# A change to a kernel

A Trainium2 kernel in raw Bass. Each change is traced through the code before it is run; then its result is given, and at the end why.

## The inputs

From the reference program:

~~~python
kernel_name = 'mk_macaron_d1_jaxref_r4_9f8d67'
~~~

The reference program's inputs, by name, type and shape:

~~~text
L0_attn_x: float32 [1, 4096, 256]
L0_attn_Wq: float32 [256, 256]
L0_attn_bq: float32 [256]
L0_attn_Wk: float32 [256, 256]
L0_attn_bk: float32 [256]
L0_attn_Wv: float32 [256, 256]
L0_attn_bv: float32 [256]
L0_attn_Wo: float32 [256, 256]
L0_attn_bo: float32 [256]
L0_ffn_router_weight: float32 [256, 8]
L0_ffn_gate_up_proj: float32 [8, 256, 512]
L0_ffn_gate_up_proj_bias: float32 [8, 512]
L0_ffn_down_proj: float32 [8, 256, 256]
L0_ffn_down_proj_bias: float32 [8, 256]
~~~

## The kernel

This version passes the check below. Parts that the changes do not touch are left out, as marked.

~~~python
from contextlib import ExitStack
import concourse.bass as bass
from concourse import mybir
ALU = mybir.AluOpType
ACT = mybir.ActivationFunctionType
AX = mybir.AxisListType
F32 = mybir.dt.float32
F32R = mybir.dt.float32r
BF16 = mybir.dt.bfloat16
I32 = mybir.dt.int32
U32 = mybir.dt.uint32
P = 128
T, H = 4096, 256
NT = T // P
NG = NT // 2
KC = H // P
E, I = 8, 256
F = 2 * I
TOPK = 2
HEADS, HD = 16, 16
ROT = 5
NQ = TOPK * NT
NS = T * TOPK // P + E
NP = NS // 2
FULL = T * TOPK // P + E - 1
RING = 4
QC = 8
QK = QC // 2
# ... lines 29 to 34 stand in the diff
MASKED = -3.0e38
SKIP = 16384.0
WEIGHTS_AT = {2: 0, 5: 1, 8: 2, 11: 3, 14: 4}
LOADS_AT = {5: 2, 8: 3, 11: 4, 14: 5}
C_ID, C_UP, C_BLK = 0, P, 2 * P
C_COS = 3 * P
C_SIN = C_COS + NT
C_P = C_SIN + NT * ROT
C_EPS = C_P + 2
C_E = C_EPS + 1
NCONST = C_E + E
NB = H
Q32, Q64 = 32, 64
WORK = 8192
def halves(s):
    return min(2, FULL - 2 * s) if isinstance(s, int) else 2
def turned(s):
    return s + 2
def evicted(s, u):
    return s + 1 if isinstance(s, int) and s < NP - 3 else NP - 3 + 2 * (s - NP + 3) + u + 1
def wait(eng, sem, n):
    if not (isinstance(n, int) and n <= 0):
        eng.wait_ge(sem, n)
def repeat(eng, count, body):
    body(0)
    with eng.Fori(1, count) as it:
        body(it)
def stages(eng, step):
    for g in range(4):
        step(g, g, 0)
    with eng.Fori(1, NG // 4 - 1) as it:
        for j in range(4):
            step(it * 4 + j, j, it)
    for g in range(NG - 4, NG):
        step(g, g % 4, g // 4)
class Steps:
    def __init__(self, eng, sem, passed):
        self.eng, self.sem, self.passed, self.n, self.done_in_body = eng, sem, passed, 0, 0
    def hold(self):
        self.eng.sem_inc(self.passed, 1)
    def mark(self, ins):
        self.n = self.n + 1
        self.done_in_body += 1
        ins.then_inc(self.sem, 1)
        return self.n
    def need(self, n):
        self.eng.wait_ge(self.sem, n)
    def done(self, ins):
        self.need(self.mark(ins))
    def stages(self, per, step):
        for g in range(4):
            step(g, g, 0)
        base = self.n
        with self.eng.Fori(1, NG // 4 - 1) as it:
            self.n, self.done_in_body = base + (it - 1) * per, 0
            for j in range(4):
                step(it * 4 + j, j, it)
            assert self.done_in_body == per, self.done_in_body
        self.n = base + (NG // 4 - 2) * per
        for g in range(NG - 4, NG):
            step(g, g % 4, g // 4)
    def loop(self, count, per, body):
        base = self.n
        body(0)
        with self.eng.Fori(1, count) as it:
            self.n, self.done_in_body = base + it * per, 0
            body(it)
            assert self.done_in_body == per, self.done_in_body
        self.n = base + count * per
def build(nc, x, Wq, bq, Wk, bk, Wv, bv, Wo, bo, Wr, Wup, bup, Wdn, bdn, consts, out):
    ctx = ExitStack()
    def sb(name, shape, dt):
        return ctx.enter_context(nc.sbuf_tensor(name, shape, dt))
    def sem(name):
        return ctx.enter_context(nc.semaphore(name))
    def scratch(name, shape, dt=F32):
        return nc.dram_tensor(name, shape, dt).ap()
    with ctx:
        xn_dram = [scratch(f"xn_dram{n}", [T, H]) for n in range(2)]
        y_dram = [scratch(f"y_dram{n}", [T * TOPK, H]) for n in range(2)]
        q_dram = scratch("q_dram", [P, NT, H])
        xs = sb("xs", [P, NT, H], F32)
        up_w = [sb(f"up_{h}", [P, KC, E, F], F32R) for h in ("hi", "lo")]
        dn_w = [sb(f"dn_{h}", [P, KC, E, H], F32R) for h in ("hi", "lo")]
        qk_w = [sb(f"qk_{h}", [P, KC, 2 * H], F32R) for h in ("hi", "lo")]
        wr = sb("wr", [P, KC, E], F32)
        biases = sb("biases", [P, NB], BF16)
        select = sb("select", [P, E + 1, P], BF16)
        first_row = sb("first_row", [P, 2, F], F32)
        up_bias = sb("up_bias", [1, 2, F], F32)
        xT = [sb(f"xT_{h}", [P, 2, 2, KC, P], F32R) for h in ("hi", "lo")]
        aT = [sb(f"aT_{h}", [P, 2, KC, P], F32R) for h in ("hi", "lo")]
        aT2 = [sb(f"aT2_{h}", [P, 2, KC, P], F32R) for h in ("hi", "lo")]
        cst = sb("cst", [P, NCONST], F32)
# ... lines 129 to 134 stand in the diff
        second = sb("second", [P, NS], F32)
        parity = sb("parity", [P, NS], U32)
        slot_gate = sb("slot_gate", [P, RING, 2], F32)
        gidx = sb("gidx", [P, NS], U32)
        sidx = sb("sidx", [P, NS], U32)
        expert = sb("expert", [1, NS], I32)
        name_col = sb("name_col", [P, E], F32)
        small = sb("small", [P, 48], F32)
        bst = sb("bst", [P, 2, 2, 6], F32)
        sbmv = sb("sbmv", [P, 8], F32)
        work = sb("work", [P, WORK], F32)
        ps = ctx.enter_context(nc.psum_tensor("ps", [P, 8, 512], F32))
        ident = cst[:, C_ID:C_ID + P]
        def area(at, *shape, dt=F32):
            n = 1
            for d in shape:
                n *= d
            words = n // 2 if dt is BF16 else n
            assert at + words <= WORK
            v = work[:, at:at + words]
            if dt is not F32:
                v = v.bitcast(dt)
            names = "abcd"[:len(shape)]
            if len(shape) == 1:
                return v
            return v.rearrange(f"p ({' '.join(names)}) -> p {' '.join(names)}",
                               **dict(zip(names[1:], shape[1:])))
        raw = area(3136, 2, 1536)
        iotaS = area(2048, P, 2, dt=BF16)
        iotaJ = area(7744, NS, 2, dt=BF16)
        span_mv = area(2560, 2, 8, 2)
        span_sd, span_inv, span_shift = [area(at, 2, 8) for at in (2592, 2608, 2624)]
        span_bst = area(2640, 8, 6)
        xn_f = [area(at, 2, H) for at in (0, 512, 6464, 7232)]
        qk_raw = area(7168, KC, 2 * H)
        xn_r = area(0, 2, 2, H)
        xTf = area(1024, 2, 2, KC, P)
        xg = area(0, RING, 2, H + 1)
        glu = area(2056, 2, 2, I)
        upv = area(3080, 2, I)
        act_v = area(3592, 2, 2, I)
        ysb = area(4616, RING, 2, H)
        aTb = [[t[:, :, :, :] for t in pair] for pair in (aT, aT2)]
        ybuf = area(0, 4, 2, TOPK, H)
        xn_a = area(2048, 4, 2, H)
        qk = area(4096, 2, 2, 2 * H)
        rotr = area(6144, 2, 2 * HEADS, ROT)
        roti = area(6464, 2, 2 * HEADS, ROT)
        wv = area(6784, KC, H)
        wo = area(7296, KC, H)
        gT = area(516, KC, H)
        sT = area(1284, KC, P)
        first_hot, second_hot = [area(at, NT, E, dt=BF16) for at in (2560, 2688)]
        hots = area(2560, 2, NT, E, dt=BF16)
# ... lines 189 to 195 stand in the diff
        iint = area(6208, 256, dt=I32)
        bstage = area(2304, NB)
        x_loaded = [sem(f"x_loaded{c}") for c in range(4)]
        consts_loaded = sem("consts_loaded")
        router_loaded = sem("router_loaded")
        out_w_loaded = sem("out_w_loaded")
        raw_loaded = [sem(f"raw_loaded{b}") for b in range(2)]
        raw_hi = sem("raw_hi")
        raw_lo = sem("raw_lo")
        folded = sem("folded")
        up_hi = sem("up_hi")
        qk_loaded, qk_folded, qk_hi, qk_lo = sem("qk_loaded"), sem("qk_folded"), sem("qk_hi"), sem("qk_lo")
        bias_in = sem("bias_in")
        bias_loaded = sem("bias_loaded")
        bias_split = sem("bias_split")
        first_tile_in = sem("first_tile_in")
        consts_made = sem("consts_made")
        iotas_made = sem("iotas_made")
        dve_step = sem("dve_step")
        pool_step = sem("pool_step")
        pool_passed = sem("pool_passed")
        dve_passed = sem("dve_passed")
        class Norm:
            def __init__(self, n):
                s = self.s = lambda name: sem(f"{name}{n}")
                self.var, self.sd, self.norm_in, self.xn = s("var"), s("sd"), s("norm_in"), s("xn")
                self.x_T, self.x_hi, self.x_lo = s("x_T"), s("x_hi"), s("x_lo")
        class Layer(Norm):
            def __init__(self, n):
                super().__init__(n)
                s = self.s
                self.xn_stored = [s(f"xn_stored_{j}") for j in range(2 if n else 4)]
                self.xn_T, self.xn_Tsb = s("xn_T"), s("xn_Tsb")
                self.logits, self.logit_sb = s("logits"), s("logit_sb")
                self.mask, self.prefix, self.gap, self.gated = s("mask"), s("prefix"), s("gap"), s("gated")
                self.gates_stored = s("gates_stored")
                self.hot_tile, self.hot, self.hot_hi = s("hot_tile"), s("hot"), s("hot_hi")
                self.name_col, self.names_T, self.names = s("name_col"), s("names_T"), s("names")
                self.hot_used, self.routed = s("hot_used"), s("routed")
                self.ones_in = s("ones_in")
                self.gathered = [s(f"gathered_{k}") for k in range(RING)]
                self.scattered = [s(f"scattered_{k}") for k in range(RING)]
                self.gu, self.glu, self.act = s("gu"), s("glu"), s("act")
                self.a_T, self.a_hi, self.a_lo = s("a_T"), s("a_hi"), s("a_lo")
                self.y_ps, self.y_sb = s("y_ps"), s("y_sb")
                self.y_loaded = [s(f"y_loaded_{j}") for j in range(4 if n else 2)]
                self.y_used = s("y_used")
        L = [Layer(0), Layer(1)]
        A = Norm(2)
        qk_ps, qk_sb, rot_parts, rot_done = sem("qk_ps"), sem("qk_sb"), sem("rot_parts"), sem("rot_done")
        rot_cos, g_used = sem("rot_cos"), sem("g_used")
        q_stored = [sem("q_stored_a"), sem("q_stored_b")]
        q_loaded = [sem(f"q_loaded_{j}") for j in range(4)]
        mid_pe, mid_dve, m_hi, m_lo = sem("mid_pe"), sem("mid_dve"), sem("m_hi"), sem("m_lo")
        q_T, q_hi, q_lo, o_ps, x_done = sem("q_T"), sem("q_hi"), sem("q_lo"), sem("o_ps"), sem("x_done")
        out_stored = sem("out_stored")
        block = ctx.enter_context(nc.Block())
        x_v = x.rearrange("b (p i) h -> p (b i) h", p=P)
        out_v = out.rearrange("b (p i) h -> p (b i) h", p=P)
        xn_v = [d.rearrange("(p i) h -> p i h", p=P) for d in xn_dram]
        y_v = [d.rearrange("(p i k) h -> p i k h", p=P, k=TOPK) for d in y_dram]
        def pair(v, g):
            return v[:, bass.ds(g * 2, 2)]
        def y_bank(s):
            return {NP - 3: 0, NP - 1: 1}.get(s, 7) if isinstance(s, int) else 7
        def hot(b):
            h, j, w = ((0, 512, 800), (6208, 6720, 1376))[b]
            return (area(h, QK, P, 2, dt=BF16), area(j, QK, NS, 2, dt=BF16),
                    area(w, 2, QK, NS * 2, dt=BF16).rearrange("p v k (j r) -> p v k j r", r=2))
        @block.sync
        def _(sp):
            sp.dma_start(cst[:, :], consts).then_inc(consts_loaded, 16)
            def load_x(c):
                sp.dma_start(xs[:, 8 * c:8 * c + 8, :], x_v[:, 8 * c:8 * c + 8, :]).then_inc(x_loaded[c], 16)
            load_x(0)
            load_x(1)
            def load_raw(e, b):
                sp.dma_start(raw[:, b, 0:KC * F].rearrange("p (c f) -> p c f", c=KC),
                             Wup[bass.ds(e, 1)].rearrange("a (c p) f -> p (a c) f", p=P)).then_inc(raw_loaded[b], 16)
                sp.dma_start(first_row[:, b, :], Wup[bass.ds(e, 1), 0:1, :].rearrange("a r f -> (a r) f").to_broadcast(
# ... lines 276 to 297 left out
            for w, w_bias, c in ((Wq, bq, 0), (Wk, bk, H)):
                load_folded(qk_raw[:, :, c:c + H], w, w_bias, qk_loaded)
                sp.dma_start(first_row[:, 0, c:c + H], w[0:1, :].to_broadcast([P, H])).then_inc(qk_loaded, 16)
            sp.dma_start(first_row[:, 1, 0:H], Wv[0:1, :].to_broadcast([P, H])).then_inc(qk_loaded, 16)
# ... lines 302 to 340 left out
        def _(pool):
# ... lines 342 to 402 left out
            def first_pass(g, j, it):
# ... lines 404 to 410 left out
                nc.gpsimd.tensor_tensor(i, i, roti, ALU.add).then_inc(rot_done, 1)
# ... lines 412 to 419 left out
        def _(act):
# ... lines 421 to 464 left out
            def logits_out(l, g, b):
                act.wait_ge(l.logits, g + 1)
                nc.scalar.activation(pair(logit, g), ps[:, 6 + b, 0:2 * E].rearrange("p (u e) -> p u e", u=2),
                                     ACT.Copy).then_inc(l.logit_sb, 1)
# ... lines 469 to 503 left out
            def gates(n):
                l = L[n]
                act.wait_ge(l.gap, 1)
                nc.scalar.activation(first_gate[:, :], small[:, 16:16 + NT], ACT.Sigmoid, scale=-1.0).then_inc(l.gated, 1)
# ... lines 508 to 664 left out
        def _(pe):
# ... lines 666 to 698 left out
            def route(l):
                pe.wait_ge(l.mask, 1)
                m, four = [t.rearrange("p i e -> p (i e)") for t in (both_hot[:, PAD:, :], four_hot)]
                nc.tensor.matmul(ps[:, 2, 0:(NT + 1) * E], upper[:, :], m, start=True, stop=False)
                for i in range(0, NT, 4):
                    ins = nc.tensor.matmul(ps[:, 2, (i + 1) * E:(NT + 1) * E], ones[:, :], four[:, 0:(NT - i) * E],
                                           start=False, stop=i == NT - 4)
# ... lines 706 to 875 left out
                    bias(o, E)
                    if u == 0:
                        pe.wait_ge(q_lo, g + 1)
                    for a in range(KC):
                        ins = product(o, xT[0][:, b, u, a, :], xT[1][:, b, u, a, :], qk_w[0][:, a, 0:H],
                                      qk_w[1][:, a, 0:H], a == KC - 1)
                ins.then_inc(o_ps, 1)
            pe.wait_ge(m_lo, 1)
            attend(0, 0)
            q_transpose(2, 2, 0)
            attend(1, 1)
            l = L[1]
            def second_pass(g, j, it):
                b, static = j % 2, isinstance(g, int)
                if not (static and g + 3 >= NG):
                    q_transpose(g + 3, (j + 3) % 4, it + (j + 3) // 4)
                if not (static and g + 2 >= NG):
                    attend(g + 2, b)
                xn_transpose(l, g, b)
                if not (static and g < 1):
                    logits(l, g - 1, 1 - b)
            stages(pe, second_pass)
            logits(l, NG - 1, 1)
            route(l)
            experts(l)
        @block.vector
        def _(dve):
            v = nc.vector
            st = Steps(dve, dve_step, dve_passed)
            dve.wait_ge(consts_loaded, 16)
            v.memset(ones[:, :], 1.0)
            v.tensor_copy(upper[:, :], cst[:, C_UP:C_UP + P]).then_inc(consts_made, 1)
            rows = small[:, 16:17 + E]
            not_first = small[:, 4:5]
            def make_select():
                st.done(v.tensor_tensor(rows, ident[:, 0:E + 1], ident[:, Q32:Q32 + E + 1], ALU.add))
                st.done(v.tensor_tensor(rows, rows, ident[:, Q64:Q64 + E + 1], ALU.add))
                st.done(v.tensor_copy(select[:, :, :], rows[:, :, None].to_broadcast([P, E + 1, P])))
                st.done(v.tensor_scalar(not_first, cst[:, C_P:C_P + 1], 1.0, -1.0, ALU.min, ALU.mult))
            def split_biases():
                dve.wait_ge(bias_loaded, 16 * 6)
                st.done(v.tensor_copy(biases[:, :], bstage))
                st.done(v.tensor_tensor(bstage, bstage, biases[:, :], ALU.subtract))
                for q in (Q32, Q64):
                    st.done(v.tensor_copy(biases[q:q + 32, :], bstage[q:q + 32]))
                st.done(v.tensor_tensor(bstage[Q64:Q64 + 32], bstage[Q64:Q64 + 32], biases[Q64:Q64 + 32, :], ALU.subtract))
                v.tensor_copy(biases[Q64:Q64 + 32, :], bstage[Q64:Q64 + 32]).then_inc(bias_split, 1)
            def fold(e, b, k):
                dve.wait_ge(raw_loaded[b], 64 * (k + 1))
                w = raw[:, b, 0:KC * F].rearrange("p (c f) -> p c f", c=KC)
                v.tensor_tensor(w, w, first_row[:, b, None, :].to_broadcast([P, KC, F]), ALU.subtract).then_inc(folded, 1)
            def fold_rows(w, row):
                v.tensor_tensor(w[:, 1, :], w[:, 1, :], row, ALU.subtract)
                return v.scalar_tensor_tensor(out=w[:, 0, :], in0=row, scalar=not_first, in1=w[:, 0, :],
                                              op0=ALU.mult, op1=ALU.add)
            mv = [[sbmv[:, 4 * b + 2 * u:4 * b + 2 * u + 2] for u in range(2)] for b in range(2)]
            def moment(b, c):
                return sbmv[:, 4 * b:4 * b + 4].rearrange("p (u c) -> p u c", c=2)[:, :, c]
            def moments(l, g, b):
                st.hold()
                for u in range(2):
                    ins = v.bn_stats(bst[:, b, u, :], xs[:, bass.ds(g * 2 + u, 1), :].rearrange("p a h -> p (a h)"))
                st.done(ins)
                st.hold()
                for u in range(2):
                    ins = v.bn_aggr(mv[b][u], bst[:, b, u, :])
                ins.then_inc(l.var, 1)
            def inverse(l, g, b):
                dve.wait_ge(l.sd, g + 1)
                return st.mark(v.reciprocal(small[:, 12 + 2 * b:14 + 2 * b], small[:, 8 + 2 * b:10 + 2 * b]))
            def normalise(l, dst, g, b, inverted):
                st.need(inverted)
                for u in range(2):
                    ins = v.tensor_scalar(dst[:, u, 0:H], xs[:, bass.ds(g * 2 + u, 1), :].rearrange("p a h -> p (a h)"),
                                          mv[b][u][:, 0:1], small[:, 12 + 2 * b + u:13 + 2 * b + u],
                                          ALU.subtract, ALU.mult)
                ins.then_inc(l.xn, 1)
            def scale_and_shift(l, g, b):
                wait(dve, l.xn, g - 1)
                st.need(inverse(l, g, b))
# ... lines 956 to 984 stand in the diff
                for t in range(8):
                    ins = v.bn_stats(span_bst[:, t, :], xs[:, 8 * c + t, :])
                st.done(ins)
                st.hold()
                for t in range(8):
                    ins = v.bn_aggr(span_mv[:, c % 2, t, :], span_bst[:, t, :])
                ins.then_inc(L[0].var, 1)
            def span_shifts(c):
                dve.wait_ge(L[0].sd, c + 1)
                wait(dve, L[0].xn, 4 * (c - 1))
                st.done(v.reciprocal(span_inv[:, c % 2, :], span_sd[:, c % 2, :]))
                v.scalar_tensor_tensor(out=span_shift[:, c % 2, :], in0=span_mv[:, c % 2, :, 0], scalar=-1.0,
                                       in1=span_inv[:, c % 2, :], op0=ALU.mult, op1=ALU.mult).then_inc(L[0].norm_in, 1)
            def fold_next(e):
                fold(e, e % 2, e // 2)
            make_select()
            span_moments(0)
            span_shifts(0)
            span_moments(1)
            fold_next(0)
            span_shifts(1)
            span_moments(2)
            fold_next(1)
            span_shifts(2)
            span_moments(3)
            fold_next(2)
            span_shifts(3)
            fold_next(3)
            fold_next(4)
            fold_next(5)
            def route(n):
                l = L[n]
                placed = area(1024, 2, NT, E)
                prod = area(1536, NT, E)
                pos = area(7136, NT, TOPK)
                by_128 = area(7200, NQ)
                posb = area(7328, 2, NQ, dt=BF16)
# ... lines 1022 to 1032 stand in the diff
                    dve.wait_ge(stored, 16 * (NG // len(l.xn_stored)))
                if n == 0:
                    fold(6, 0, 3)
                v.memset(tiles[:, :, 0:8], 0.0)
                dve.wait_ge(l.prefix, 1)
                st.done(v.tensor_scalar(by_tile_rows, ps[:, 2, NT * E:(NT + 1) * E], (P - 1) / 2, 1.0 / P, ALU.add,
                                        ALU.mult))
                st.done(v.tensor_scalar(tiles[:, 0, 8:16], by_tile_rows, ROUND, -ROUND, ALU.add, ALU.add))
                c = 0
                for d in (1, 2, 4):
                    st.done(v.tensor_tensor(tiles[:, 1 - c, 8:16], tiles[:, c, 8:16], tiles[:, c, 8 - d:16 - d],
                                            ALU.add))
                    c = 1 - c
                before = tiles[:, c, 7:15]
                st.done(v.scalar_tensor_tensor(out=prod, in0=before[:, None, :].to_broadcast([P, NT, E]), scalar=float(P),
                                               in1=ps[:, 2, 0:NT * E].rearrange("p (i e) -> p i e", e=E),
                                               op0=ALU.mult, op1=ALU.add))
                st.done(v.tensor_tensor(placed, hots, prod[:, None].to_broadcast([P, 2, NT, E]), ALU.mult))
                st.done(v.tensor_reduce(pos.rearrange("p i k -> p k i"), placed, AX.X, ALU.add))
                rows = pos.rearrange("p i k -> p (i k)")
                st.done(v.tensor_scalar(by_128, rows, -(P - 1) / 2, 1.0 / P, ALU.add, ALU.mult))
                st.done(v.tensor_scalar(posb[:, 0, :], by_128, ROUND, -ROUND, ALU.add, ALU.add))
                st.done(v.scalar_tensor_tensor(out=posb[:, 1, :], in0=posb[:, 0, :], scalar=-float(P), in1=rows,
                                               op0=ALU.mult, op1=ALU.add))
                st.done(v.tensor_scalar(name_col[:, 1:E], before[:, 1:E], 2.0, cst[:, C_P:C_P + 1], ALU.mult, ALU.is_le))
                v.tensor_reduce(name_col[:, 0:1], name_col[:, 1:E], AX.X, ALU.add).then_inc(l.name_col, 1)
                for ch in range(NQC):
                    if n == 0 and ch == 1:
                        fold(7, 1, 3)
                    if ch >= 2:
                        dve.wait_ge(l.hot_used, ch - 1)
                    hs, ht, values = hot(ch % 2)
                    def column(src, n):
                        return src[:, ch * QC:(ch + 1) * QC].rearrange("p (k r) -> p k r", r=2)[:, :, None, :].to_broadcast(
                            [P, QK, n, 2])
                    v.tensor_tensor(ht, iotaJ[:, None].to_broadcast([P, QK, NS, 2]), column(posb[:, 0, :], NS),
                                    ALU.is_equal).then_inc(l.hot_tile, 1)
                    v.tensor_tensor(hs, iotaS[:, None].to_broadcast([P, QK, P, 2]), column(posb[:, 1, :], P), ALU.is_equal)
                    dve.wait_ge(l.hot_tile, ch + 1)
                    v.tensor_tensor(values[:, 0], column(numbers[:, :], NS), ht, ALU.mult).then_inc(l.hot, 1)
                dve.wait_ge(l.hot_used, NQC)
                st.done(v.tensor_copy(nam[:, 1, :], ps[:, 3, 0:NS]))
                st.done(v.scalar_tensor_tensor(out=nam[:, 1, :], in0=ps[:, 3, NS:2 * NS], scalar=float(NQ // 2),
                                               in1=nam[:, 1, :], op0=ALU.mult, op1=ALU.add))
                st.done(v.tensor_scalar(gidx[:, :], nam[:, 1, :], -1.0, 0.0, ALU.add, ALU.max))
                st.done(v.tensor_single_scalar(gidx[:, :], gidx[:, :], 1, ALU.logical_shift_right))
                dve.wait_ge(l.names, 1)
                v.engine_nop().then_inc(l.routed, 1)
                st.done(v.tensor_scalar(nam[:, 0, :], nam[:, 1, :], 0.0, SKIP, ALU.is_equal, ALU.mult))
                st.done(v.scalar_tensor_tensor(out=sidx[:, :], in0=nam[:, 1, :], scalar=-1.0, in1=nam[:, 0, :],
                                               op0=ALU.add, op1=ALU.add))
                st.done(v.tensor_single_scalar(parity[:, :], sidx[:, :], 1, ALU.bitwise_and))
                st.done(v.tensor_copy(second[:, :], parity[:, :]))
                st.done(v.tensor_scalar(sign[:, :], second[:, :], -1.0, 0.5, ALU.mult, ALU.add))
                st.done(v.tensor_scalar(second[:, :], second[:, :], 0.5, None, ALU.mult))
                if n == 0:
                    split_biases()
            def experts(l):
                def gates_in(s, k):
                    for u in range(halves(s)):
                        v.scalar_tensor_tensor(out=slot_gate[:, k, u:u + 1], in0=xg[:, k, u, H:H + 1],
                                               scalar=sign[:, bass.ds(s * 2 + u, 1)],
                                               in1=second[:, bass.ds(s * 2 + u, 1)], op0=ALU.mult, op1=ALU.add)
                def x_lo_tile(b, u):
                    dve.wait_ge(l.x_hi, u + 1)
                    v.tensor_tensor(xT[1][:, b, u], ps[:, 5 * u, 0:KC * P].rearrange("p (c t) -> p c t", c=KC),
                                    xT[0][:, b, u].bitcast(F32), ALU.subtract).then_inc(l.x_lo, 1)
                def x_lo(s, b, k):
                    dve.wait_ge(l.x_hi, turned(s))
                    n = halves(s)
                    gates_in(s, k)
                    v.tensor_tensor(xT[1][:, b, 0:n],
                                    ps[:, b, :].rearrange("p (u c t) -> p u c t", u=2, c=KC)[:, 0:n],
                                    xT[0][:, b, 0:n].bitcast(F32), ALU.subtract).then_inc(l.x_lo, 1)
                def a_lo(s, b):
                    dve.wait_ge(l.a_hi, s + 1)
                    n = halves(s)
                    v.tensor_tensor(aTb[b][1][:, 0:n],
                                    ps[:, 6, :].rearrange("p (u c t) -> p u c t", u=2, c=KC)[:, 0:n],
                                    aTb[b][0][:, 0:n].bitcast(F32), ALU.subtract).then_inc(l.a_lo, 1)
# ... lines 1113 to 1154 left out
            def combine(l, g, j, k, between=None):
                dve.wait_ge(l.y_loaded[j], 16 * (k + 1))
                def add(c):
                    return v.tensor_tensor(pair(xs, g), pair(xs, g), ybuf[:, j, :, c, :], ALU.add)
                first = st.mark(add(0))
# ... lines 1160 to 1162 left out
                add(1).then_inc(l.y_used, 1)
# ... lines 1164 to 1169 left out
            def rotate(g, b):
# ... lines 1171 to 1173 left out
                sin = cst[:, bass.ds(g * 2 * ROT + C_SIN, 2 * ROT)].rearrange("p (u j) -> p u j", u=2)[
                    :, :, None, :].to_broadcast([P, 2, 2 * HEADS, ROT])
                v.tensor_tensor(rotr, w[:, :, :, 0:ROT, 1], sin, ALU.mult)
                v.tensor_tensor(roti, w[:, :, :, 0:ROT, 0], sin, ALU.mult).then_inc(rot_parts, 1)
            def rotate_whole(g, b):
# ... lines 1179 to 1182 left out
                sin = cst[:, bass.ds(g * 2 * ROT + C_SIN, 2 * ROT)].rearrange("p (u j) -> p u j", u=2)[
                    :, :, None, :].to_broadcast([P, 2, 2 * HEADS, ROT])
# ... lines 1185 to 1189 left out
                v.tensor_tensor(i, i, roti, ALU.add).then_inc(rot_done, 1)
# ... lines 1191 to 1220 left out
            v.tensor_tensor(sT, ps[:, 5, 0:KC * P].rearrange("p (a k) -> p a k", a=KC),
                            cst[:, None, C_BLK:C_BLK + P].to_broadcast([P, KC, P]), ALU.mult).then_inc(mid_dve, 1)
# ... lines 1223 to 1230 left out
            def add_out(g, b):
                dve.wait_ge(o_ps, g + 1)
                xr = pair(xs, g)
                v.tensor_tensor(xr, xr, ps[:, 4 + b, :].rearrange("p (u h) -> p u h", u=2), ALU.add).then_inc(x_done, 1)
# ... lines 1235 to 1261 left out
def constants():
# ... lines 1263 to 1271 left out
    c[:, C_COS:C_COS + NT] = np.cos(angles[:, 0]).reshape(P, NT)
    c[:, C_SIN:C_SIN + NT * ROT] = np.sin(angles).reshape(P, NT * ROT)
# ... lines 1274 to 1291 left out
~~~

## The check

Each version is built for the chip and then run in the instruction-level simulator with its race detector on. The run must end, and the outputs must be finite and agree with the reference within bounds. A version can fail by a data race, a semaphore race, a deadlock, NaN or inf, wrong values, a read of memory that it has not written, or a refusal by the build. The simulator fills memory that was never written with NaN and refuses most reads of bytes that still belong to an earlier tile.

## Change 1, to the kernel above

~~~diff
--- before.py
+++ after.py
@@ -29,6 +29,7 @@
 NQC = NQ // QC
 PAD = 2
 ROUND = 12582912.0
+EARLY = 28
 LIMIT, ALPHA = 7.0, 1.702
 EPS = 1e-5
 GLU_LIMIT = 6.9999536
@@ -129,6 +130,7 @@
         ones = sb("ones", [P, P], BF16)
         numbers = sb("numbers", [P, NQ], BF16)
         upper = sb("upper", [P, P], BF16)
+        ranks = sb("ranks", [P, 2, NT, E], F32)
         logit = sb("logit", [P, NT, E], F32)
         first_gate = sb("first_gate", [P, NT], F32)
         sign = sb("sign", [P, NS], F32)
@@ -189,7 +191,7 @@
         ahead = area(2816, 2 * (PAD + NT) + 1, E, dt=BF16)
         both_hot, two_hot = ahead[:, 0:PAD + NT + 1, :], ahead[:, PAD + NT + 1:, :]
         four_hot = area(1024, NT, E, dt=BF16)
-        equal, candidate = [area(at, NT, E) for at in (1536, 1792)]
+        equal, candidate = ranks[:, 0], ranks[:, 1]
         top = area(7040, 2, NT)
         pick = area(7104, NT)
         qin = area(3136, 4, 2, H)
@@ -956,29 +958,30 @@
                 v.scalar_tensor_tensor(out=small[:, 2 * b:2 + 2 * b], in0=moment(b, 0), scalar=-1.0,
                                        in1=small[:, 12 + 2 * b:14 + 2 * b], op0=ALU.mult,
                                        op1=ALU.mult).then_inc(l.norm_in, 1)
-            def select_tiles():
-                lo, n = 0, NT
+            def select_tiles(lo, n):
                 wide = [P, n, E]
                 tiles_in = slice(lo, lo + n)
                 lg = logit[:, tiles_in, :]
+                same, ranked = equal[:, tiles_in, :], candidate[:, tiles_in, :]
                 eiota = cst[:, None, C_E:C_E + E].to_broadcast(wide)
                 for k, one_hot in enumerate((first_hot, second_hot)):
                     best, at = top[:, k, tiles_in], pick[:, tiles_in]
                     st.done(v.tensor_reduce(best, lg, AX.X, ALU.max))
-                    st.done(v.tensor_tensor(equal, lg, best[:, :, None].to_broadcast(wide), ALU.is_equal))
-                    st.done(v.scalar_tensor_tensor(out=candidate, in0=equal, scalar=-float(E), in1=eiota,
+                    st.done(v.tensor_tensor(same, lg, best[:, :, None].to_broadcast(wide), ALU.is_equal))
+                    st.done(v.scalar_tensor_tensor(out=ranked, in0=same, scalar=-float(E), in1=eiota,
                                                    op0=ALU.mult, op1=ALU.add))
-                    st.done(v.tensor_reduce(at, candidate, AX.X, ALU.min))
-                    st.done(v.tensor_tensor(one_hot[:, tiles_in, :], candidate, at[:, :, None].to_broadcast(wide),
+                    st.done(v.tensor_reduce(at, ranked, AX.X, ALU.min))
+                    st.done(v.tensor_tensor(one_hot[:, tiles_in, :], ranked, at[:, :, None].to_broadcast(wide),
                                             ALU.is_equal))
                     if k == 0:
                         st.done(v.scalar_tensor_tensor(out=lg, in0=one_hot[:, tiles_in, :], scalar=MASKED, in1=lg,
                                                        op0=ALU.mult, op1=ALU.add))
-                st.done(v.tensor_tensor(both_hot[:, PAD:PAD + n, :], first_hot[:, tiles_in, :], second_hot[:, tiles_in, :],
+                st.done(v.tensor_tensor(both_hot[:, PAD + lo:PAD + lo + n, :], first_hot[:, tiles_in, :],
+                                        second_hot[:, tiles_in, :], ALU.add))
+            def sum_tiles():
+                st.done(v.tensor_tensor(two_hot[:, PAD:, :], both_hot[:, PAD:PAD + NT, :], both_hot[:, PAD - 1:PAD + NT - 1, :],
                                         ALU.add))
-                st.done(v.tensor_tensor(two_hot[:, PAD:, :], both_hot[:, PAD:PAD + n, :], both_hot[:, PAD - 1:PAD + n - 1, :],
-                                        ALU.add))
-                st.done(v.tensor_tensor(four_hot, two_hot[:, PAD:, :], two_hot[:, PAD - 2:PAD + n - 2, :], ALU.add))
+                st.done(v.tensor_tensor(four_hot, two_hot[:, PAD:, :], two_hot[:, PAD - 2:PAD + NT - 2, :], ALU.add))
             def span_moments(c):
                 dve.wait_ge(x_loaded[c], 16)
                 st.hold()
@@ -1022,11 +1025,14 @@
                 tiles = area(7400, 2, 16)
                 by_tile_rows = area(7440, E)
                 nam = area(7460, 2, NS)
-                dve.wait_ge(l.logit_sb, NG)
                 dve.wait_ge(iotas_made, n + 1)
+                dve.wait_ge(l.logit_sb, EARLY // 2)
                 st.mark(v.memset(ahead[:, 0:PAD, :], 0.0))
                 st.mark(v.memset(ahead[:, PAD + NT:2 * PAD + NT + 1, :], 0.0))
-                select_tiles()
+                select_tiles(0, EARLY)
+                dve.wait_ge(l.logit_sb, NG)
+                select_tiles(EARLY, NT - EARLY)
+                sum_tiles()
                 v.engine_nop().then_inc(l.mask, 1)
                 v.tensor_tensor(small[:, 16:16 + NT], top[:, 1, :], top[:, 0, :], ALU.subtract).then_inc(l.gap, 1)
                 for stored in l.xn_stored:
~~~

### Trace

1. The diff, in order.
   - `EARLY = 28` is added.
   - A new SBUF tensor `ranks` [P, 2, 32, 8] F32 is added.
   - `equal`, `candidate` move from `work` words 1536..2048 to `ranks`.
   - `select_tiles(lo, n)` takes a range. It touches `logit`, `top`, `pick`, `first_hot`, `second_hot`, `both_hot`, `equal` and `candidate`, and reads `cst`.
   - The sums into `two_hot` and `four_hot` move to `sum_tiles()`.
   - `route` waits `iotas_made`, then `logit_sb` 14, and selects 28 tiles. It then waits `logit_sb` 16, selects 4 tiles, sums, and raises `l.mask`.

2. Sizes. T = 4096 gives NT = 32, NG = 16, NQ = 64, NS = 72, and `ranks` costs 2·32·8·4 = 2048 bytes.
   - Large tensors: xs 32768, up_w 65536, dn_w 32768, qk_w 8192, work 32768, together 172032.
   - Next: xT 8192, aT and aT2 8192, first_row 4096, up_bias 4096, select 2304, cst 587·4 = 2348, together 29228, running 201260.
   - Rest: wr 64, biases 512, ones/numbers/upper 640, logit 1024, first_gate 128, sign/second/parity 864, slot_gate 32, gidx/sidx 576, expert 288, name_col 32, small 192, bst 96, sbmv 32, together 4480, giving 205740.
   - With `ranks` the total is 207788. The Trainium skill's SBUF page gives about 208 KiB usable, so about 5,000 bytes remain. Small padding fits.

3. Do the 28 tiles match the first wait? `logits_out` writes `pair(logit, g)`, tiles 2g and 2g+1, and raises `logit_sb` by 1. At 14, groups 0..13 are in, which is tiles 0..27. `select_tiles(0, 28)` reads exactly `logit[:, 0:28]`. The last trip is lo = 28, n = 4, reading tiles 28..31 after `logit_sb` 16. The in-place MASKED write touches tiles 0..27 only, while ScalarE may still write words 224..255 of `logit`. Those bytes are disjoint.

4. Indices of the outputs. `both_hot[:, PAD + lo:PAD + lo + n, :]` is rows 2..29, then 30..33. The memsets cover `ahead` rows 0..1 and 34..36, which are `both_hot` row 34 and `two_hot` rows 0..1. `sum_tiles` reads `both_hot` 2..33 and 1..32, writes `two_hot` 2..33, then reads 2..33 and 0..31. Every row has a writer. `four_hot` gets all 32 rows. The matmul mask `both_hot[:, PAD:, :]` reads rows 2..34, all written. The values equal those of one whole-width call, because each tile's reduction runs over E only.

5. Same-engine ordering. The memsets use `st.mark`, which raises `dve_step` with no wait. The next `st.done` waits for a larger total, covering both memsets. Each link in the selection chain is `st.done`. The second call adds 12 marks outside any `Steps.stages` or `Steps.loop` body, so no `done_in_body` assertion changes. `hold()` is not called in the changed code, so `dve_passed` keeps its count. `mask` is raised after `sum_tiles` has waited, and `gap` comes after every `top` value is complete.

6. What still runs while the early selection writes? Groups 14 and 15 are then on their way through normalisation, store, transpose and router matmul. The early writes land in `first_hot` 2560..2672, `second_hot` 2688..2800, `ahead` 2816..3092, `top` 7040..7104, `pick` 7104..7136, tiles 0..27 of `logit`, and `ranks`.
   - `xTf` is words 1024..2048. The old `equal` and `candidate` at 1536..2048 would have been inside it, and the move to `ranks` removes that overlap. `four_hot` at 1024..1152 is inside it too, but `sum_tiles` runs after `logit_sb` 16.
   - `xn_f` is 0..1024, 6464..6976 and 7232..7744. None meets 7040..7136.
   - `raw` is 3136..6208, starting 44 words past `ahead`. `iotaS` 2048..2176, `iint` 6208..6464 and `iotaJ` 7744..7816 are also clear.

7. Layer 0 has one real overlap. `span_mv` is 2560..2592, `span_sd` 2592..2608, `span_inv` 2608..2624, `span_shift` 2624..2640 and `span_bst` 2640..2688. `first_hot` for tiles 0..27 covers 2560..2672. Span 3 (tiles 24..31) keeps its inverse and shift in slot 1, words 2616..2624 and 2632..2640. Can group 15's normalisation read them after VectorE has overwritten them?
   - The form -mean·inv fits a scale-and-bias activation, and `logits_out` is on ScalarE. The Trainium skill's PSUM page calls the ScalarE queue strict FIFO.
   - If ScalarE normalises group 15 before `logits_out` of group 13, then `logit_sb` 14 covers the read. The lines that would fix this (421 to 464 and 469 to 503) are left out.
   - Four `xn_f` buffers and four store semaphores indicate normalisation running some groups ahead. In the printed second pass PE calls `xn_transpose(l, g, b)` before `logits(l, g - 1, 1 - b)`. If layer 0 is alike, logits of group 13 follow the transpose of group 14, so one further group of lookahead suffices. The printed lines show no race here, yet they do not close it fully.

8. `span_sd` and `span_mv`: VectorE read `span_sd` in `span_shifts(3)` after `L[0].sd` 4, and its own reads precede the `st.done` waits that `select_tiles` passes before its first write to `first_hot`, so those waits cover them. No later reader of these two is printed.

9. Layer 1. `xn_a` is 2048..4096 and covers `first_hot` and `ahead`. It belongs to the attention pass. Is it still being read? The second pass uses `qin` 3136..5184, needs stored q of all earlier groups, and appears to normalise into `xn_r` 0..1024. By `logit_sb` 14 of layer 1 the attention transposes are long past. `wv` 6784..7296 covers `top` and `pick`, and it feeds the middle section before the second pass. No tile of groups 14 or 15 sits in the written words.

10. The layer 1 stores of groups 14 and 15 read `xn_r` 0..1024, and the early phase writes nothing there. The `xn_stored` waits still precede `hot(0)` at words 0..1024.

11. Deadlock. `iotas_made` n+1 was already required before selection, and now stands before the `logit_sb` waits. Would Pool need anything that VectorE does in between? The old code did nothing there either: the two waits only exchanged places. 14 is below 16, and ScalarE reaches 16 with no new VectorE output needed, since only waits stood there before.

12. Operands. `equal[:, tiles_in, :]` has shape [P, 28, 8], then [P, 4, 8], matching `wide`. All are SBUF operands starting at partition 0, with F32 or BF16 one-hots as before. No PSUM bank is touched by the new early part.

13. Weighing. Indices, values, space and waits hold up. The riskiest new access is `first_hot` over `span_inv` and `span_shift` while groups 14 and 15 finish. It is covered by `dve.wait_ge(l.logit_sb, EARLY // 2)` if ScalarE's normalisation runs ahead of its logit copies, as the buffer count suggests. The forecast is a pass, with a data race as the remaining risk.

Verdict before the run: it passes the check (chance of passing: 80 in 100).

### Result

The version passed the check. It also gave the right result on a Trainium2 chip.

## Why change 1 passed

A near version failed with a data race:

~~~text
RaceCondition: Single-core race (core 0)
WRITE(work) without proper synchronization with prior op READ(work) which is PE instruction #125, but this WRITE is only synchronized with PE instructions through #116.
Prior Instruction I-3151 :  PE Matmult wait:S[xn_Tsb0]>=16 out=[dt.float32@ps_set+3584:[[4096, 128], [1, 8]]] in=[dt.float32@wr_set:[[16, 128], [1, 8]], dt.float32@work_set+1536:[[8192, 128], [1, 128]]] start_tensor_calc=True stop_tensor_calc=False tile_size=(128, 128) tile_position=(0, 0) 
[cut]
~~~

From that version to this one:

~~~diff
--- before.py
+++ after.py
@@ -131,4 +131,5 @@
         numbers = sb("numbers", [P, NQ], BF16)
         upper = sb("upper", [P, P], BF16)
+        ranks = sb("ranks", [P, 2, NT, E], F32)
         logit = sb("logit", [P, NT, E], F32)
         first_gate = sb("first_gate", [P, NT], F32)
@@ -191,5 +192,5 @@
         both_hot, two_hot = ahead[:, 0:PAD + NT + 1, :], ahead[:, PAD + NT + 1:, :]
         four_hot = area(1024, NT, E, dt=BF16)
-        equal, candidate = [area(at, NT, E) for at in (1536, 1792)]
+        equal, candidate = ranks[:, 0], ranks[:, 1]
         top = area(7040, 2, NT)
         pick = area(7104, NT)
~~~

The easiest place to break is the scratch of the early selection. `dve.wait_ge(l.logit_sb, EARLY // 2)` waits for 14, so only groups 0 to 13 are known to be through the router matmul. PE may still be reading `xTf`, `area(1024, 2, 2, KC, P)`, words 1024 to 2047, for groups 14 and 15.

The near version kept `equal` and `candidate` at words 1536 and 1792. The 28 tiles write 224 words in each, 1536 to 1759 and 1792 to 2015, all inside buffer 1 of `xTf`. Its message names a PE Matmult waiting `xn_Tsb0` >= 16, writing `ps_set+3584` (bank 7) and reading `work_set+1536`. That fits group 15's router product. The write to `work` was ordered only through PE instruction #116, not #125. The message, as printed, does not name the writing instruction; it is likely the `is_equal` into `equal`.

`ranks = sb("ranks", [P, 2, NT, E], F32)` with `equal, candidate = ranks[:, 0], ranks[:, 1]` takes both out of `work`. `four_hot`, at 1024 to 1151, still overlaps `xTf`, but `sum_tiles()` follows `dve.wait_ge(l.logit_sb, NG)`, which covers all 16 groups.

The rule comes from the message and code: a write over reused scratch that another engine reads needs a wait covering its last reader.

The trace in hindsight. The forecast was right. Step 6 decided it: it placed the old 1536 to 2048 scratch inside `xTf`, saw the move to `ranks`, and put `four_hot` after `logit_sb` 16. It did not follow the wait to PE's group 15 read, which the near message shows. Step 10 has one wrong extent: it puts `hot(0)` at words 0 to 1024, but its three areas start at 0, 512 and 800 and end at word 1376. The waits still precede all of it, so its conclusion stands. The recount otherwise agrees: 207788 bytes, 12 marks, `ahead` ending at word 3092.

Step 7 rested on left-out ScalarE lines and on "If layer 0 is alike". The overlap of `first_hot` with `span_inv` and `span_shift` is real, and the clean run indicates that those reads are ordered. Step 9 also guessed the use of `xn_r` and the end of the attention reads; the pass shows no race there. Step 13 ranked `first_hot` above the scratch that the near version broke.

To carry over. When a wait is lowered so that part of a stage starts early, list every scratch range that the early part writes and check it against the buffers that the groups not yet waited for still read. Leave each write that overlaps them behind a wait that covers their last reader or move it to storage of its own.
